# A change to a kernel

A Trainium2 kernel in raw Bass. Each change is traced through the code before it is run; then its result is given, and at the end why.

## The inputs

The reference program's inputs, by name, type and shape:

~~~text
L0_attn_x: float32 [8, 1024, 512]
L0_attn_time_decay: float32 [512]
L0_attn_time_first: float32 [512]
L0_attn_time_mix_k: float32 [1, 1, 512]
L0_attn_time_mix_v: float32 [1, 1, 512]
L0_attn_time_mix_r: float32 [1, 1, 512]
L0_attn_Wk: float32 [512, 512]
L0_attn_Wv: float32 [512, 512]
L0_attn_Wr: float32 [512, 512]
L0_attn_Wo: float32 [512, 512]
L0_ffn_scores: float32 [2048, 8]
L0_ffn_expert_weights: float32 [2048, 2]
L0_ffn_top_experts: int32 [2048, 2]
L0_ffn_w1: float32 [512, 4096]
L0_ffn_w2: float32 [4096, 512]
L0_c: float32 [8, 512]
L0_wmod: float32 [512, 3072]
~~~

## The kernel

This version passes the check below. Parts that the changes do not touch are left out, as marked.

~~~python
from contextlib import ExitStack
import concourse.bass as bass
from concourse import mybir
P = 128
F32 = mybir.dt.float32
F32R = mybir.dt.float32r
ALU = mybir.AluOpType
ACT = mybir.ActivationFunctionType
EPS = 1e-5
LN_EXP_SET = 6
NEG_HUGE = -1e38
GATE_FLOOR = 0.25
B, T, C = 8, 1024, 512
CT = C // P
ST = 512
TT_ = ST // P
STEPS = B * T // ST
NTOK = 2048
FT = 4
FH = 4096
GROUPS = FH // (FT * P)
CHUNKS = NTOK // ST
TOKT = NTOK // P
MK, MV, MR, MO = range(4)
SPLIT = 2
SCALE1, SHIFT1, SCALE2, SHIFT2 = range(4)
def attention(nc, io, per, scratch, out):
    with ExitStack() as ctx:
        def sb(name, shape, dt=F32):
            return ctx.enter_context(nc.sbuf_tensor(name, shape, dt))
        def sem(name):
            return ctx.enter_context(nc.semaphore(name))
        xin = sb("xin", [P, 2, TT_, C])
        xres = sb("xres", [P, TT_, C])
# ... lines 35 to 58 left out
        proj = [ctx.enter_context(nc.psum_tensor(f"proj{m}", [P, 2, ST], F32)) for m in range(3)]
        misc = ctx.enter_context(nc.psum_tensor("misc", [P, 2, ST], F32))
# ... lines 61 to 104 left out
        mod2_rows_ready = sem("mod2_rows_ready")
        mod2_in_psum = sem("mod2_in_psum")
        mod2_ready = sem("mod2_ready")
        wt_in_psum = sem("wt_in_psum")
        wt_hi_ready = sem("wt_hi_ready")
        wt_lo_ready = sem("wt_lo_ready")
        wt_even = sem("wt_even")
        wt_odd = sem("wt_odd")
        x_loaded = [sem("x_loaded0"), sem("x_loaded1")]
        xres_loaded = sem("xres_loaded")
        gate_loaded = sem("gate_loaded")
        out_stored = sem("out_stored")
        mod_ready = sem("mod_ready")
        bn_ready = sem("bn_ready")
        mv_ready = sem("mv_ready")
        lnv_ready = sem("lnv_ready")
        rstd_ready = sem("rstd_ready")
        nmr_ready = sem("nmr_ready")
        xn_ready = sem("xn_ready")
        xnT_in_psum = sem("xnT_in_psum")
        shift_ready = sem("shift_ready")
# ... lines 126 to 155 left out
        logm_ready = sem("logm_ready")
        inv_ready = sem("inv_ready")
        num_ready = sem("num_ready")
        y_ready = sem("y_ready")
        o_in_psum = sem("o_in_psum")
        wo_ready = sem("wo_ready")
        res_ready = sem("res_ready")
        x_rows = io["x"].rearrange("(s t p) c -> s p t c", t=TT_, p=P)
        out_rows = out.rearrange("(s t p) c -> s p t c", t=TT_, p=P)
        block = ctx.enter_context(nc.Block())
        def over_batches(eng, batch):
            batch(0, first=True, last=False)
            with eng.Fori(1, B - 1) as b:
                batch(b, first=False, last=False)
            batch(B - 1, first=False, last=True)
        @block.sync
        def _(sp):
            def load_x(b, h):
                s = b * 2 + h
                sp.dma_start(xin[:, h], x_rows[bass.ds(s, 1)].rearrange("o p t c -> (o p) t c")
                             ).then_inc(x_loaded[h], 16)
            def load_gate(b):
                sp.dma_start(gate[:], scratch["gates"][0, bass.ds(b, 1), :].to_broadcast([P, C])
                             ).then_inc(gate_loaded, 16)
            def residual(step, wait_stored):
                if wait_stored:
                    sp.wait_ge(out_stored, step * 16)
                sp.dma_start(xres[:], x_rows[bass.ds(step, 1)].rearrange("o p t c -> (o p) t c")
                             ).then_inc(xres_loaded, 16)
                sp.wait_ge(res_ready, step * 4 + 4)
                sp.dma_start(out_rows[bass.ds(step, 1)].rearrange("o p t c -> (o p) t c"), xres[:]
                             ).then_inc(out_stored, 16)
            sp.dma_start(c_in, io["c"]).then_inc(c_loaded, 16)
            for i, name in enumerate(("mix_k", "mix_v", "mix_r", "decay", "first")):
                sp.dma_start(chan_rows[i * CT:(i + 1) * CT, :], io[name].rearrange("(c p) -> c p", p=P)
                             ).then_inc(chan_loaded, 16)
            wmod_rows = io["wmod"].rearrange("(k p) n -> p k n", p=P)
            for m, name in enumerate(("Wk", "Wv", "Wr", "Wo")):
                if m == 2:
                    load_x(0, 0)
                    sp.dma_start(wmod1, wmod_rows[:, :, 0:2 * C]).then_inc(wmod1_loaded, 16)
                sp.dma_start(w_raw[m], io[name].rearrange("(t p) c -> p t c", p=P)).then_inc(w_loaded[m], 16)
            load_x(0, 1)
            sp.dma_start(wmod_ga, wmod_rows[:, :, 2 * C:3 * C]).then_inc(wmod_ga_loaded, 16)
# ... lines 200 to 202 left out
            def batch(b, first, left):
                for h in range(2):
                    s = b * 2 + h
                    if first and h == 1:
                        sp.wait_ge(gate_rows_ready, 1)
                        sp.dma_start(scratch["gates"].rearrange("g b c -> b g c"), gate_rows).then_inc(gates_stored, 16)
                        sp.wait_ge(gates_stored, 16)
                        load_gate(b)
                    if not first and h == 0:
                        sp.wait_ge(wo_ready, b * 4)
                        load_gate(b)
                    if left > h:
                        sp.wait_ge(xnT_in_psum, s * 4 + 8)
                        load_x(b + 1 + h, 1 - h)
                    if left == 0 and h == 0:
                        sp.wait_ge(xnT_in_psum, STEPS * 4)
                        sp.dma_start(wmod2.rearrange("p k q c -> p k (q c)"), wmod_rows[:, :, 3 * C:5 * C]
                                     ).then_inc(wmod2_loaded, 16)
                    if not (first and h == 0):
                        residual(s - 1, not first)
            batch(0, True, 2)
            with sp.Fori(1, B - 2) as b:
                batch(b, False, 2)
            batch(B - 2, False, 1)
            batch(B - 1, False, 0)
            step = STEPS - 1
            sp.wait_ge(out_stored, step * 16)
            sp.dma_start(xres[:], x_rows[step]).then_inc(xres_loaded, 16)
            for t in range(TT_):
                sp.wait_ge(res_ready, step * 4 + t + 1)
                sp.dma_start(out_rows[step, :, t], xres[:, t]).then_inc(out_stored, 16)
            sp.wait_ge(out_stored, (step + TT_) * 16)
        @block.gpsimd
        def _(pool):
            pool.memset(per["ident"][:], 0.0).then_inc(ident_zero, 1)
            pool.memset(per["eps"][:], EPS).then_inc(eps_ready, 1)
            pool.wait_ge(ident_zero, 1)
            pool.affine_select(out=per["ident"][:], in_=per["ident"][:], compare_op=ALU.not_equal, fill=1.0, base=0,
                               pattern=[[-1, P]], channel_multiplier=1).then_inc(ident_ready, 1)
        @block.scalar
        def _(act):
            def transposed_weights(m):
                for c in range(0, CT, 1 if m < SPLIT else 2):
                    act.wait_ge(wt_in_psum, 4 * m + c + 1)
                    if m < SPLIT:
                        nc.scalar.activation(per["wT_hi"][:, m, c, :], proj[2][:, c % 2], ACT.Copy
                                             ).then_inc(wt_hi_ready, 1)
                    else:
                        nc.scalar.activation(per["wT"][:, m - SPLIT, c, :], proj[2][:, 0], ACT.Copy
                                             ).then_inc(wt_even, 1)
            def rstd_of(s):
                act.wait_ge(mv_ready, s * 4 + 4)
                nc.scalar.activation(lnv[:], mv[:, :, 1], ACT.Ln, bias=per["eps"][:, 0:1]).then_inc(lnv_ready, 1)
                act.wait_ge(lnv_ready, s + 1)
                nc.scalar.activation(rstd[:], lnv[:], ACT.Exp, scale=-0.5).then_inc(rstd_ready, 1)
            def normalise(s, h):
                act.wait_ge(nmr_ready, s + 1)
                for t in range(TT_):
                    nc.scalar.activation(xin[:, h, t], xin[:, h, t], ACT.Identity, bias=nmr[:, t:t + 1],
                                         scale=rstd[:, t:t + 1]).then_inc(xn_ready, 1)
            def modulate(s, b, cs, first_step):
                act.wait_ge(mod_ready, b + 1)
                act.wait_ge(shift_ready, s + 1)
                if not first_step:
                    act.wait_ge(mixsum_ready, s * 12)
                for c in cs:
                    act.wait_ge(xnT_in_psum, s * 4 + c + 1)
                    nc.scalar.activation(hT[:, c, 1:ST + 1], misc[:, c % 2], ACT.Identity,
                                         bias=mod[:, SHIFT1, c:c + 1], scale=mod[:, SCALE1, c:c + 1]
                                         ).then_inc(hT_ready, 1)
# ... lines 273 to 284 left out
            def mix_leading(s, m, old):
                if old:
                    act.wait_ge(in_psum[m], s * 2)
                for k in range(0, CT, 2):
                    act.wait_ge(mixsum_ready, s * 12 + 4 * m + k + 2)
                    nc.scalar.activation(mix_hi[:, m, k:k + 2], mix[m][:, k:k + 2], ACT.Copy).then_inc(mixhi_ready, 1)
            def evacuate_kv(u, q, m, old):
                act.wait_ge(in_psum[m], u + 1)
                if old and m == 0:
                    act.wait_ge(kp_ready, u)
                if old and m == 1:
                    act.wait_ge(y_ready, u - 1)
                nc.scalar.activation(kb if m == 0 else vb[:, q], proj[m][:], ACT.Copy
                                     ).then_inc(k_ready if m == 0 else v_ready, 1)
            def evacuate_r(u, old):
                act.wait_ge(in_psum[2], u + 1)
                if old:
                    act.wait_ge(logm_ready, u)
                nc.scalar.activation(mb, proj[2][:], ACT.Relu, scale=-1.0).then_inc(m_ready, 1)
                nc.scalar.activation(eb, proj[2][:], ACT.Abs).then_inc(absr_ready, 1)
                act.wait_ge(absr_ready, u + 1)
                nc.scalar.activation(eb, eb, ACT.Exp, scale=-1.0).then_inc(eb_ready, 1)
            def state_weights(u, p):
                act.wait_ge(kp_ready, u + 1)
                for i in range(2):
                    c = 2 * p + i
                    nc.scalar.activation(e1[:, i], kp[:, i], ACT.Relu, bias=per["neg_w"][:, c:c + 1]
                                         ).then_inc(e1_arg, 1)
                    nc.scalar.activation(ha[:, i], kp[:, i], ACT.Relu, bias=per["w"][:, c:c + 1], scale=-1.0
                                         ).then_inc(ha_arg, 1)
                act.wait_ge(e1_arg, u * 2 + 2)
                nc.scalar.activation(e1[:], e1[:], ACT.Exp, scale=-1.0).then_inc(e1_ready, 1)
                act.wait_ge(ha_arg, u * 2 + 2)
                nc.scalar.activation(ha[:], ha[:], ACT.Exp, scale=-1.0).then_inc(ha_ready, 1)
            def output_weights(u, p, old):
                if old:
                    act.wait_ge(y_ready, u)
                for i in range(2):
                    c = 2 * p + i
                    nc.scalar.activation(ga[:, i], kp[:, i], ACT.Relu, bias=per["neg_u"][:, c:c + 1], scale=-1.0
                                         ).then_inc(ga_arg, 1)
                    nc.scalar.activation(gb[:, i], kp[:, i], ACT.Relu, bias=per["chan"][:, 4, c:c + 1]
                                         ).then_inc(gb_arg, 1)
                act.wait_ge(ga_arg, u * 2 + 2)
                nc.scalar.activation(ga[:], ga[:], ACT.Exp, scale=-1.0).then_inc(ga_ready, 1)
                act.wait_ge(gb_arg, u * 2 + 2)
                nc.scalar.activation(gb[:], gb[:], ACT.Exp, scale=-1.0).then_inc(gb_ready, 1)
            def log_den(u):
                act.wait_ge(full_den_ready, u + 1)
                nc.scalar.activation(ga[:], ga[:], ACT.Ln).then_inc(log_ready, 1)
            def inverse(u):
                act.wait_ge(logm_ready, u + 1)
                nc.scalar.activation(ga[:], ga[:], ACT.Exp, scale=-1.0).then_inc(inv_ready, 1)
            act.add_instruction(mybir.InstLoadActFuncSet(name=nc.get_next_instruction_name(),
                                                         act_func_set_id=LN_EXP_SET, ins=[], outs=[]))
            act.wait_ge(cT_in_psum, 1)
            nc.scalar.activation(silu_exp[:], cT_ps, ACT.Exp, scale=-1.0).then_inc(c_exp_ready, 1)
# ... lines 342 to 348 left out
            act.wait_ge(mod_rows_in_psum, 1)
            nc.scalar.activation(mod_rows[:, 0], proj[1][0:B, 0], ACT.Copy).then_inc(mod_rows_ready, 1)
            modulate(0, 0, range(CT), True)
            mixprods(0, 0, range(CT), False)
# ... lines 353 to 364 left out
            def batch(b, first, last):
                for h in range(2):
                    s = b * 2 + h
                    u = b * 4 + 2 * h
                    ahead = not (last and h == 1)
                    nb = b + h
                    behind = not (first and h == 0)
                    if ahead:
                        modulate(s + 1, nb, range(0, 2), False)
                    evacuate_r(u, behind)
                    if ahead:
                        mixprods(s + 1, 0, range(0, 2), True)
                    log_den(u)
                    evacuate_kv(u + 1, 1, 0, True)
                    if ahead:
                        modulate(s + 1, nb, range(2, 4), False)
                    inverse(u)
                    if ahead:
                        mixprods(s + 1, 0, range(2, 4), True)
                    state_weights(u + 1, 1)
                    if ahead:
                        mix_leading(s + 1, 0, True)
                    evacuate_kv(u + 1, 1, 1, behind)
                    if ahead:
                        mixprods(s + 1, 1, range(CT), True)
                    output_weights(u + 1, 1, True)
                    if ahead:
                        mix_leading(s + 1, 1, True)
                    if not last:
                        rstd_of(s + 2)
                    evacuate_r(u + 1, True)
                    if ahead:
                        evacuate_kv(u + 2, 0, 0, True)
                        mixprods(s + 1, 2, range(CT), True)
                    log_den(u + 1)
                    if not last:
                        normalise(s + 2, h)
                    inverse(u + 1)
                    if ahead:
                        state_weights(u + 2, 0)
                        evacuate_kv(u + 2, 0, 1, True)
                        output_weights(u + 2, 0, True)
            over_batches(act, batch)
            for q in range(2):
                act.wait_ge(mod2_rows_in_psum, q + 1)
                nc.scalar.activation(mod2_rows[:, q], proj[0][0:B, q], ACT.Copy).then_inc(mod2_rows_ready, 1)
        @block.tensor
        def _(pe):
            def transposes(s, h, cs, old):
                pe.wait_ge(xn_ready, s * 4 + 4)
                for c in cs:
                    if c >= 2:
                        pe.wait_ge(hT_ready, s * 4 + c - 1)
                    elif old:
                        pe.wait_ge(res_ready, s * 4 - 9 + c)
                    for t in range(TT_):
                        last = nc.tensor.transpose(misc[:, c % 2, t * P:(t + 1) * P], xin[:, h, t, c * P:(c + 1) * P],
                                                   per["ident"][:])
                    last.then_inc(xnT_in_psum, 1)
            def project(s, h, p, u, ms, old):
                for m in ms:
                    if m < SPLIT:
                        pe.wait_ge(mixlo_ready, s * 2 * SPLIT + 2 * m + 2)
                    else:
                        pe.wait_ge(mixsum_ready, s * 12 + 4 * m + 4)
                    if old:
# ... lines 431 to 443 left out
                    last.then_inc(in_psum[m], 1)
            def out_project(s, b, h, ts, ahead):
                pe.wait_ge(wo_ready, b * 4 + 4)
                pe.wait_ge(y_ready, s * 2 + 2)
                for t in ts:
                    if t >= 2:
                        pe.wait_ge(res_ready, s * 4 + t - 1)
                    elif ahead:
                        pe.wait_ge(hT_ready, s * 4 + 8 + t + 3)
                    else:
                        pe.wait_ge(res_ready, s * 4 - 1 + t)
                    for c in range(CT):
                        last = nc.tensor.matmul(misc[:, t % 2], yT[:, h, c, t * P:(t + 1) * P], wo_ga[:, c],
                                                start=(c == 0), stop=(c == CT - 1))
                    last.then_inc(o_in_psum, 1)
            def transpose_weights(m):
                pe.wait_ge(w_loaded[m], 16)
# ... lines 461 to 470 left out
            def modulation(dest, w, col):
                for k in range(CT):
                    last = nc.tensor.matmul(dest, siluT[:, k, :], w[:, k, col * C:(col + 1) * C], start=(k == 0),
                                            stop=(k == CT - 1))
                return last
            def gates():
                pe.wait_ge(hT_ready, 8)
                pe.wait_ge(wmod_ga_loaded, 16)
                modulation(misc[0:B, 0], wmod_ga, 0)
                pe.wait_ge(wmod_gb_loaded, 16)
                modulation(misc[0:B, 1], wmod_gb, 0).then_inc(gates_in_psum, 1)
            pe.wait_ge(ident_ready, 1)
            pe.wait_ge(chan_loaded, 80)
# ... lines 484 to 512 left out
            def batch(b, first, last):
                for h in range(2):
                    s = b * 2 + h
                    u = b * 4 + 2 * h
                    ahead = not (last and h == 1)
                    if ahead:
                        if first:
                            pe.wait_ge(hT_ready, s * 4 + 4)
                        if first and h == 1:
                            pe.wait_ge(gates_taken, 3)
                        transposes(s + 1, 1 - h, range(0, 2), not first)
                    project(s, h, 1, u + 1, range(0, 1), True)
                    if ahead:
                        transposes(s + 1, 1 - h, range(2, 4), not first)
                    project(s, h, 1, u + 1, range(1, 3), True)
                    behind = not (first and h == 0)
                    if behind:
                        out_project(s - 1, b - 1 + h, 1 - h, range(0, 2), ahead)
                    else:
                        gates()
                    if ahead:
                        project(s + 1, 1 - h, 0, u + 2, range(0, 1), True)
                    if behind:
                        out_project(s - 1, b - 1 + h, 1 - h, range(2, 4), ahead)
                    if ahead:
                        project(s + 1, 1 - h, 0, u + 2, range(1, 3), True)
            over_batches(pe, batch)
            pe.wait_ge(wmod2_loaded, 16)
            pe.wait_ge(k_ready, STEPS * 2)
            for q in range(2):
                for k in range(CT):
                    last = nc.tensor.matmul(proj[0][0:B, q], siluT[:, k, :], wmod2[:, k, 1 - q], start=(k == 0),
                                            stop=(k == CT - 1))
                last.then_inc(mod2_rows_in_psum, 1)
            pe.wait_ge(v_ready, STEPS * 2)
            pe.wait_ge(mod2_rows_ready, 2)
            for q in range(2):
# ... lines 550 to 555 left out
        def _(dve):
            def stats(s, h, x_count, ts, old):
                if old:
                    dve.wait_ge(lnv_ready, s)
                dve.wait_ge(x_loaded[h], x_count)
                for t in ts:
                    nc.vector.bn_stats(bn6[:, t], xin[:, h, t]).then_inc(bn_ready, 1)
            def aggregate():
                for t in range(TT_):
                    nc.vector.bn_aggr(mv[:, t], bn6[:, t]).then_inc(mv_ready, 1)
            def neg_mean_rstd(s, old):
                if old:
                    dve.wait_ge(xn_ready, s * 4)
                dve.wait_ge(mv_ready, s * 4 + 4)
                dve.wait_ge(rstd_ready, s + 1)
                nc.vector.scalar_tensor_tensor(out=nmr[:], in0=mv[:, :, 0], scalar=-1.0, in1=rstd[:],
                                               op0=ALU.mult, op1=ALU.mult).then_inc(nmr_ready, 1)
            def shift(s, h, first_step):
                if not first_step:
                    dve.wait_ge(mixsum_ready, s * 12)
                if h == 0:
                    nc.vector.memset(hT[:, :, 0], 0.0).then_inc(shift_ready, 1)
                else:
                    dve.wait_ge(hT_ready, s * 4)
                    nc.vector.tensor_copy(hT[:, :, 0], hT[:, :, ST]).then_inc(shift_ready, 1)
            def batch_mod(b, wait_free):
                if wait_free:
                    dve.wait_ge(hT_ready, b * 8)
                nc.vector.tensor_copy(mod[:], per["modT"][:, bass.ds(b, 1), 0:2, :].rearrange("p o q c -> p (o q) c")
                                      ).then_inc(mod_ready, 1)
            def add_shifted(s, m, cs):
                for c in cs:
                    if m == 0 and c == 0:
                        dve.wait_ge(shift_ready, s + 1)
                    dve.wait_ge(mixprod_ready, s * 12 + 4 * m + c + 1)
                    nc.vector.scalar_tensor_tensor(out=mix[m][:, c], in0=hT[:, c, 0:ST],
                                                   scalar=per["one_less_mix"][:, m, c:c + 1], in1=mix[m][:, c],
                                                   op0=ALU.mult, op1=ALU.add).then_inc(mixsum_ready, 1)
            def mix_rest(s, m, ks):
                for k in ks:
                    dve.wait_ge(mixhi_ready, s * 2 * SPLIT + 2 * m + k // 2 + 1)
                    nc.vector.tensor_tensor(mix_lo[:, m, k:k + 2], mix[m][:, k:k + 2], mix_hi[:, m, k:k + 2],
                                            ALU.subtract).then_inc(mixlo_ready, 1)
            def state_start(u, p, h):
                st = state[:, p]
                if h == 0:
                    nc.vector.memset(st[:, 0, :, 0], NEG_HUGE).then_inc(init_ready, 1)
                    nc.vector.memset(st[:, 1:3, :, 0], 0.0).then_inc(init_ready, 1)
                else:
                    nc.vector.tensor_copy(st[:, 0, :, 0], st[:, 0, :, ST]).then_inc(init_ready, 1)
                    nc.vector.tensor_copy(st[:, 1:3, :, 0], st[:, 1:3, :, ST]).then_inc(init_ready, 1)
            def running_max(u, p):
                st = state[:, p]
                dve.wait_ge(k_ready, u + 1)
                dve.wait_ge(init_ready, u * 2 + 2)
                for i in range(2):
                    c = 2 * p + i
                    nc.vector.tensor_tensor_scan(st[:, 0, i, 1:ST + 1], per["w"][:, c:c + 1].to_broadcast([P, ST]),
                                                 kb[:, i], st[:, 0, i, 0:1], ALU.add, ALU.max
                                                 ).then_inc(max_ready, 1)
                dve.wait_ge(max_ready, u * 2 + 2)
                nc.vector.tensor_tensor(kp[:], kb[:], st[:, 0, :, 0:ST], ALU.subtract).then_inc(kp_ready, 1)
            def denominator_states(u, p):
                st = state[:, p]
                dve.wait_ge(ha_ready, u + 1)
                dve.wait_ge(e1_ready, u + 1)
                for i in range(2):
                    nc.vector.tensor_tensor_scan(st[:, 2, i, 1:ST + 1], e1[:, i], ha[:, i], st[:, 2, i, 0:1],
                                                 ALU.mult, ALU.add).then_inc(den_state, 1)
            def weighted_values(u, q):
                dve.wait_ge(v_ready, u + 1)
                dve.wait_ge(den_state, u * 2 + 2)
                nc.vector.tensor_tensor(ha[:], ha[:], vb[:, q], ALU.mult).then_inc(e2v_ready, 1)
            def numerator_states(u, p):
                st = state[:, p]
                dve.wait_ge(e2v_ready, u + 1)
                for i in range(2):
                    nc.vector.tensor_tensor_scan(st[:, 1, i, 1:ST + 1], e1[:, i], ha[:, i], st[:, 1, i, 0:1],
                                                 ALU.mult, ALU.add).then_inc(num_state, 1)
            def outputs(u, p, q):
                st = state[:, p]
                dve.wait_ge(e2v_ready, u + 1)
                dve.wait_ge(ga_ready, u + 1)
                nc.vector.tensor_tensor(vb[:, q], ga[:], vb[:, q], ALU.mult).then_inc(n2_ready, 1)
                dve.wait_ge(gb_ready, u + 1)
                dve.wait_ge(num_state, u * 2 + 2)
                state_part = gb.rearrange("p (o i) t -> p o i t", o=1).to_broadcast([P, 2, 2, ST])
                nc.vector.tensor_tensor(state_bufs[:], state_part, st[:, 1:3, :, 0:ST], ALU.mult
                                        ).then_inc(state_out, 1)
            def denominator(u):
                dve.wait_ge(state_out, u + 1)
                nc.vector.tensor_tensor(ga[:], ga[:], ha[:], ALU.add).then_inc(den_ready, 1)
            def full_denominator(u, q):
                dve.wait_ge(eb_ready, u + 1)
                dve.wait_ge(den_ready, u + 1)
                nc.vector.scalar_tensor_tensor(out=ga[:], in0=eb, scalar=1.0, in1=ga[:], op0=ALU.add,
                                               op1=ALU.mult).then_inc(full_den_ready, 1)
                dve.wait_ge(n2_ready, u + 1)
                nc.vector.tensor_tensor(vb[:, q], vb[:, q], e1[:], ALU.add).then_inc(num_ready, 1)
            def log_plus_m(u):
                dve.wait_ge(log_ready, u + 1)
                dve.wait_ge(m_ready, u + 1)
                nc.vector.tensor_tensor(ga[:], ga[:], mb, ALU.add).then_inc(logm_ready, 1)
            def output(u, p, q, h, s, wait_free):
                if wait_free:
                    dve.wait_ge(o_in_psum, s * 4 - 4)
                dve.wait_ge(num_ready, u + 1)
                dve.wait_ge(inv_ready, u + 1)
                nc.vector.tensor_tensor(yT[:, h, 2 * p:2 * p + 2], vb[:, q], ga[:], ALU.mult).then_inc(y_ready, 1)
            def gate_projection(b):
                dve.wait_ge(o_in_psum, b * 8)
                dve.wait_ge(gate_loaded, b * 16 + 16)
                for c in range(CT):
                    nc.vector.tensor_tensor(wo_ga[:, c], per["wT"][:, MO - SPLIT, c], gate[:], ALU.mult
                                            ).then_inc(wo_ready, 1)
            def residual(step, ts):
                for t in ts:
                    dve.wait_ge(o_in_psum, step * 4 + t + 1)
                    dve.wait_ge(xres_loaded, step * 16 + 16)
                    nc.vector.tensor_tensor(xres[:, t], misc[:, t % 2], xres[:, t], ALU.add).then_inc(res_ready, 1)
            def transposed_weights(m):
                if m < SPLIT:
                    for c in range(CT):
                        dve.wait_ge(wt_hi_ready, 4 * m + c + 1)
                        nc.vector.tensor_tensor(per["wT_lo"][:, m, c, :], proj[2][:, c % 2], per["wT_hi"][:, m, c, :],
                                                ALU.subtract).then_inc(wt_lo_ready, 1)
                else:
                    for c in range(1, CT, 2):
                        dve.wait_ge(wt_in_psum, 4 * m + c + 1)
                        nc.vector.tensor_copy(per["wT"][:, m - SPLIT, c, :], proj[2][:, 1]).then_inc(wt_odd, 1)
            def modulation_rows(ps, first_row, done):
                for q in range(2):
                    nc.vector.tensor_scalar(per["modT"][:, :, first_row + q, :].rearrange("p b c -> p c b"), ps[:, q],
                                            1.0 - q, None, ALU.add).then_inc(done, 1)
            dve.wait_ge(chan_in_psum, 1)
            nc.vector.tensor_copy(per["chan"][:].rearrange("p i c -> p (i c)"), chan_ps).then_inc(chan_ready, 1)
            dve.wait_ge(c_exp_ready, 1)
            nc.vector.tensor_scalar(silu_den[:], silu_exp[:], 1.0, None, ALU.add).then_inc(silu_step, 1)
            dve.wait_ge(silu_step, 1)
            nc.vector.reciprocal(silu_rec[:], silu_den[:]).then_inc(silu_step, 1)
            dve.wait_ge(silu_step, 2)
            nc.vector.tensor_tensor(siluT[:], cT_ps, silu_rec[:], ALU.mult).then_inc(silu_step, 1)
            dve.wait_ge(chan_ready, 1)
            nc.vector.tensor_scalar(per["one_less_mix"][:], per["chan"][:, 0:3, :], -1.0, 1.0, ALU.mult, ALU.add
                                    ).then_inc(const_ready, 1)
            nc.vector.tensor_scalar(per["neg_u"][:], per["chan"][:, 4, :], -1.0, None, ALU.mult
# ... lines 702 to 731 left out
            def gates():
                dve.wait_ge(gates_in_psum, 1)
                nc.vector.tensor_scalar(gate_rows, misc[0:B], 0.0, 2.0, ALU.is_ge, ALU.mult).then_inc(gates_taken, 1)
                nc.vector.tensor_scalar(gate_abs, misc[0:B], -1.0, None, ALU.mult).then_inc(gates_taken, 1)
                dve.wait_ge(gates_taken, 2)
                nc.vector.scalar_tensor_tensor(out=gate_abs, in0=gate_abs, scalar=GATE_FLOOR, in1=misc[0:B],
                                               op0=ALU.max, op1=ALU.max).then_inc(gates_taken, 1)
                dve.wait_ge(gates_taken, 3)
                nc.vector.scalar_tensor_tensor(out=gate_rows, in0=gate_rows, scalar=1.0, in1=gate_abs,
                                               op0=ALU.subtract, op1=ALU.mult).then_inc(gate_rows_ready, 1)
            def batch(b, first, last):
                for h in range(2):
# ... lines 744 to 755 left out
                    if not last:
                        stats(s + 2, h, b * 16 + 32, range(3, TT_), True)
                    numerator_states(u, 0)
                    outputs(u, 0, 0)
# ... lines 760 to 775 left out
                        aggregate()
                    if ahead:
                        mix_rest(s + 1, 0, (0,))
                    weighted_values(u + 1, 1)
                    if ahead:
                        mix_rest(s + 1, 0, (2,))
                    numerator_states(u + 1, 1)
                    if ahead:
                        add_shifted(s + 1, 1, range(CT))
                    if behind:
                        residual(s - 1, range(0, 2))
                    if ahead:
                        mix_rest(s + 1, 1, (0, 2))
                    if not last:
                        neg_mean_rstd(s + 2, True)
                    outputs(u + 1, 1, 1)
                    if ahead:
                        state_start(u + 2, 0, 1 - h)
                        add_shifted(s + 1, 2, range(0, 1))
                    denominator(u + 1)
                    if ahead:
                        add_shifted(s + 1, 2, range(1, 2))
                    full_denominator(u + 1, 1)
                    if ahead:
                        add_shifted(s + 1, 2, range(2, 4))
                    log_plus_m(u + 1)
                    if ahead:
                        running_max(u + 2, 0)
                    output(u + 1, 1, 1, h, s, not first)
                    if behind:
                        residual(s - 1, range(2, 4))
                    else:
                        gates()
            over_batches(dve, batch)
            dve.wait_ge(mod2_in_psum, 1)
            modulation_rows(mod2_ps, SCALE2, mod2_ready)
            residual(STEPS - 1, range(TT_))
def ffn(nc, io, per, out):
    with ExitStack() as ctx:
        def sb(name, shape, dt=F32):
            return ctx.enter_context(nc.sbuf_tensor(name, shape, dt))
        def sem(name):
            return ctx.enter_context(nc.semaphore(name))
        xT_hi = sb("xT_hi", [P, CT, NTOK], F32R)
        xT_lo = sb("xT_lo", [P, CT, NTOK], F32R)
        w1_hi = sb("w1_hi", [P, 2, CT, FT * P], F32R)
# ... lines 822 to 836 left out
        gate = wraw[:, 0:2]
        x1 = sb("x1", [P, 2, TT_, C])
        up = ctx.enter_context(nc.psum_tensor("up", [P, FT, ST], F32))
        down = ctx.enter_context(nc.psum_tensor("down", [P, TT_, C], F32))
        x_tile_loaded = [sem(f"ffn_x_tile_loaded{t}") for t in range(TT_)]
        x_loaded = [sem(f"ffn_x_loaded{c}") for c in range(CHUNKS)]
        ew_loaded = sem("ew_loaded")
# ... lines 844 to 875 left out
        JOBS = 2 * CHUNKS
        TURNS = GROUPS // 2
        def over_turns(eng, turn):
            turn(0, True, False)
            with eng.Fori(1, TURNS - 1) as it:
                turn(it, False, False)
            turn(TURNS - 1, False, True)
        @block.sync
        def _(sp):
            for t in range(TT_):
                sp.dma_start(y[:, t], rows[:, t]).then_inc(x_tile_loaded[t], 16)
            sp.dma_start(wraw[:], w_rows[0][0]).then_inc(wraw_loaded[0], 16)
            for c in range(1, CHUNKS):
                sp.dma_start(y[:, 4 * c:4 * c + 4], rows[:, 4 * c:4 * c + 4]).then_inc(x_loaded[c], 16)
            sp.wait_ge(wlo_ready[0], 2)
            sp.dma_start(wraw[:], w_rows[1][0]).then_inc(wraw_loaded[1], 16)
            sp.dma_start(ew[:], io["ew"].rearrange("(n p) k -> p n k", p=P)).then_inc(ew_loaded, 16)
            with sp.Fori(1, GROUPS) as g:
                for i in range(2):
                    if i == 0:
                        sp.wait_ge(wlo_ready[1], g * 2)
                    else:
                        sp.wait_ge(wlo_ready[0], g * 2 + 2)
                    sp.dma_start(wraw[:], w_rows[i][bass.ds(g, 1)].rearrange("o p c n -> (o p) c n")
                                 ).then_inc(wraw_loaded[i], 16)
            for c in range(2):
                sp.dma_start(x1[:, c], rows[:, 4 * c:4 * c + 4]).then_inc(x1_loaded[c], 16)
            sp.wait_ge(wlo_ready[1], GROUPS * 2)
            for b in range(2):
                sp.dma_start(gate[:, b], per["gates"][1, b:b + 1, :].to_broadcast([P, C])).then_inc(gates_loaded, 16)
            for n in range(TOKT):
                sp.wait_ge(sum_ready, n + 1)
                sp.dma_start(rows[:, n], y[:, n]).then_inc(final_stored, 16)
                if n == 3 or n == 7:
                    c = n // 4 + 2
                    sp.dma_start(x1[:, c % 2], rows[:, 4 * c:4 * c + 4]).then_inc(x1_loaded[c % 2], 16)
            sp.wait_ge(final_stored, TOKT * 16)
        @block.scalar
        def _(act):
            def split_weights(g, q, i):
                act.wait_ge(wraw_loaded[i], g * 16 + 16)
                for k in range(2):
                    nc.scalar.activation(w_hi[i][:, q, 2 * k:2 * k + 2], wraw[:, 2 * k:2 * k + 2], ACT.Copy
                                         ).then_inc(whi_ready[i], 1)
            def gelu(job, q, raw_used, half_used):
                for f in range(FT):
                    act.wait_ge(h_in_psum, job * 4 + f + 1)
                    if raw_used or f >= 2:
                        act.wait_ge(hlo_ready, job * 4 - 1 + f)
                    nc.scalar.activation(h_raw[:, f % 2], up[:, f], ACT.Gelu_apprx_tanh).then_inc(gelu_ready, 1)
                    act.wait_ge(gelu_ready, job * 4 + f + 1)
                    if f == 0 and half_used:
                        act.wait_ge(y_in_psum, job * 4 - 4)
                    nc.scalar.activation(h_hi[:, q, f], h_raw[:, f % 2], ACT.Copy).then_inc(hhi_ready, 1)
            def chunk_rstd(c):
                ts = slice(4 * c, 4 * c + 4)
                act.wait_ge(mv_ready, 4 * c + 4)
                nc.scalar.activation(lnv[:, ts], mv[:, ts, 1], ACT.Ln, bias=per["eps"][:, 0:1]).then_inc(lnv_ready, 1)
                act.wait_ge(lnv_ready, c + 1)
                nc.scalar.activation(rstd[:, ts], lnv[:, ts], ACT.Exp, scale=-0.5).then_inc(rstd_ready, 1)
            def chunk_normalise(c):
                act.wait_ge(nmr_ready, c + 1)
                for t in range(4 * c, 4 * c + 4):
                    nc.scalar.activation(y[:, t], y[:, t], ACT.Identity, bias=nmr[:, t:t + 1], scale=rstd[:, t:t + 1]
                                         ).then_inc(xn_ready, 1)
# ... lines 941 to 969 left out
            def turn(it, first, last):
                for j in range(JOBS):
                    job = it * JOBS + j
                    if not (last and j == JOBS - 1):
                        gelu(job + 1, (j + 1) % 2, True, not (first and j == 0))
                    if j % CHUNKS in (1, 2) and not (last and j > CHUNKS):
                        g = it * 2 + j // CHUNKS
                        if j % CHUNKS == 1 and not (first and j == 1):
                            act.wait_ge(y_in_psum, g * 16)
                        split_weights(g + 1, (j // CHUNKS + 1) % 2, j % CHUNKS - 1)
            over_turns(act, turn)
        @block.gpsimd
        def _(pool):
            for c in range(CHUNKS):
                pool.wait_ge(xnT_in_psum, 4 * c + 4)
                pool.memset(y[:, 4 * c:4 * c + 4], 0.0).then_inc(zero_ready, 1)
        @block.tensor
        def _(pe):
            def first_product(job, g, q, chunk, fs, prologue, group0):
                pe.wait_ge(wlo_ready[0], g * 2 + 2)
                for f in fs:
                    if not prologue:
                        pe.wait_ge(gelu_ready, job * 4 - 3 + f)
                    ft, ts = slice(f * P, (f + 1) * P), slice(chunk * ST, (chunk + 1) * ST)
                    for c in range(CT):
                        if group0 and f == fs[0]:
                            pe.wait_ge(xlo_ready, 4 * chunk + c + 1)
                        hi, lo = w1_hi[:, q, c, ft], w1_lo[:, q, c, ft]
                        nc.tensor.matmul(up[:, f], hi, xT_hi[:, c, ts], start=(c == 0), stop=False)
                        nc.tensor.matmul(up[:, f], hi, xT_lo[:, c, ts], start=False, stop=False)
                        last = nc.tensor.matmul(up[:, f], lo, xT_hi[:, c, ts], start=False, stop=(c == CT - 1))
                    last.then_inc(h_in_psum, 1)
            def second_product(job, g, q, hq, old):
                pe.wait_ge(hlo_ready, job * 4 + 4)
                pe.wait_ge(wlo_ready[1], g * 2 + 2)
                for t in range(TT_):
                    if old:
                        pe.wait_ge(y_ready, job * 4 - 3 + t)
                    else:
                        pe.wait_ge(xT_ready, 4 * CHUNKS)
                    ts = slice(t * P, (t + 1) * P)
                    for f in range(FT):
                        hi, lo = h_hi[:, hq, f, ts], h_lo[:, hq, f, ts]
                        nc.tensor.matmul(down[:, t], hi, w2_hi[:, q, f], start=(f == 0), stop=False)
                        nc.tensor.matmul(down[:, t], hi, w2_lo[:, q, f], start=False, stop=False)
                        last = nc.tensor.matmul(down[:, t], lo, w2_hi[:, q, f], start=False, stop=(f == FT - 1))
                    last.then_inc(y_in_psum, 1)
            def chunk_transposes(c):
                if c < 2:
                    pe.wait_ge(xn_ready, 4 * c + 4)
                else:
                    pe.wait_ge(xn_late_ready, 4 * c - 4)
                for k in range(CT):
                    if c >= 1:
                        pe.wait_ge(xT_ready, 4 * c - 3 + k)
                    for t in range(TT_):
                        last = nc.tensor.transpose(down[:, k, t * P:(t + 1) * P], y[:, 4 * c + t, k * P:(k + 1) * P],
                                                   per["ident"][:])
                    last.then_inc(xnT_in_psum, 1)
            chunk_transposes(0)
            first_product(0, 0, 0, 0, range(0, 2), True, True)
            chunk_transposes(1)
            first_product(0, 0, 0, 0, range(2, 4), True, True)
            first_product(1, 0, 0, 1, range(0, 1), False, True)
            chunk_transposes(2)
            first_product(1, 0, 0, 1, range(1, 3), False, True)
            chunk_transposes(3)
            first_product(1, 0, 0, 1, range(3, 4), False, True)
            def turn(it, first, last):
                for j in range(JOBS):
                    job = it * JOBS + j
                    n = j + 1
                    if not (first and j == 0 or last and j == JOBS - 1):
                        first_product(job + 1, it * 2 + n // CHUNKS, (n // CHUNKS) % 2, n % CHUNKS, range(FT), False,
                                      first and n < CHUNKS)
                    second_product(job, it * 2 + j // CHUNKS, j // CHUNKS, j % 2, not (first and j == 0))
            over_turns(pe, turn)
        @block.vector
        def _(dve):
            def split_rest(g, q, i):
                for k in range(2):
                    dve.wait_ge(whi_ready[i], g * 2 + k + 1)
                    nc.vector.tensor_tensor(w_lo[i][:, q, 2 * k:2 * k + 2], wraw[:, 2 * k:2 * k + 2],
                                            w_hi[i][:, q, 2 * k:2 * k + 2], ALU.subtract
                                            ).then_inc(wlo_ready[i], 1)
            def h_rest(job, q, half_used):
                for f in range(FT):
                    dve.wait_ge(hhi_ready, job * 4 + f + 1)
                    if f == 0 and half_used:
                        dve.wait_ge(y_in_psum, job * 4 - 4)
                    nc.vector.tensor_tensor(h_lo[:, q, f], h_raw[:, f % 2], h_hi[:, q, f], ALU.subtract
                                            ).then_inc(hlo_ready, 1)
            def accumulate(job, chunk, old):
                for t in range(TT_):
                    n = chunk * TT_ + t
                    dve.wait_ge(y_in_psum, job * 4 + t + 1)
                    if old:
                        dve.wait_ge(y_ready, job * 4 - 4 * CHUNKS + t + 1)
                    nc.vector.tensor_tensor(y[:, n], down[:, t], y[:, n], ALU.add).then_inc(y_ready, 1)
            def chunk_stats(c):
                for t in range(4 * c, 4 * c + 4):
                    dve.wait_ge(x_loaded[c] if c else x_tile_loaded[t], 16)
                    nc.vector.bn_stats(bn6[:, t], y[:, t]).then_inc(bn_ready, 1)
                for t in range(4 * c, 4 * c + 4):
                    dve.wait_ge(bn_ready, t + 1)
                    nc.vector.bn_aggr(mv[:, t], bn6[:, t]).then_inc(mv_ready, 1)
            def chunk_neg_mean_rstd(c):
                ts = slice(4 * c, 4 * c + 4)
                dve.wait_ge(mv_ready, 4 * c + 4)
                dve.wait_ge(rstd_ready, c + 1)
                nc.vector.scalar_tensor_tensor(out=nmr[:, ts], in0=mv[:, ts, 0], scalar=-1.0, in1=rstd[:, ts],
                                               op0=ALU.mult, op1=ALU.mult).then_inc(nmr_ready, 1)
            def chunk_normalise(c):
                dve.wait_ge(nmr_ready, c + 1)
                for t in range(4 * c, 4 * c + 4):
                    nc.vector.tensor_scalar(y[:, t], y[:, t], rstd[:, t:t + 1], nmr[:, t:t + 1], ALU.mult, ALU.add
                                            ).then_inc(xn_late_ready, 1)
            def chunk_rest(c):
                for k in range(CT):
                    dve.wait_ge(xhi_ready, 4 * c + k + 1)
                    cs = slice(c * ST, (c + 1) * ST)
                    nc.vector.tensor_tensor(xT_lo[:, k, cs], h_raw[:, k % 2], xT_hi[:, k, cs], ALU.subtract
                                            ).then_inc(xlo_ready, 1)
# ... lines 1093 to 1109 left out
            dve.wait_ge(ew_loaded, 16)
            nc.vector.tensor_tensor(wsum[:], ew[:, :, 0], ew[:, :, 1], ALU.add).then_inc(wsum_ready, 1)
            dve.wait_ge(zero_ready, CHUNKS)
            def finish(chunk):
# ... lines 1114 to 1136 left out
def adaln_rwkv_ffn(nc, io, out):
    with ExitStack() as ctx:
        def sb(name, shape, dt=F32):
            return ctx.enter_context(nc.sbuf_tensor(name, shape, dt))
        scratch = {"gates": nc.dram_tensor("gates", (2, B, C), F32, kind="Internal").ap()}
# ... lines 1142 to 1153 left out
        with ExitStack() as attention_only:
            for name, count, dt in (("wT", 4 - SPLIT, F32), ("wT_hi", SPLIT, F32R), ("wT_lo", SPLIT, F32R)):
                per[name] = attention_only.enter_context(nc.sbuf_tensor(name, [P, count, CT, C], dt))
            attention(nc, io, per, scratch, out)
        ffn(nc, io, per, out)
_INS = {
# ... lines 1160 to 1164 left out
def kernel(**inputs):
# ... lines 1166 to 1170 left out
    arrays, io = {}, {}
    for name, short in _INS.items():
# ... lines 1173 to 1178 left out
        io[short] = nc.dram_tensor(f"in_{short}", a.shape, _mybir.dt.from_np(a.dtype), kind="ExternalInput").ap()
    out = nc.dram_tensor("out_0", (B * T, C), _mybir.dt.float32, kind="ExternalOutput").ap()
# ... lines 1181 to 1184 left out
~~~

## The check

Each version is built for the chip and then run in the instruction-level simulator with its race detector on. The run must end, and the outputs must be finite and agree with the reference within bounds. A version can fail by a data race, a semaphore race, a deadlock, NaN or inf, wrong values, a read of memory that it has not written, or a refusal by the build. The simulator fills memory that was never written with NaN and refuses most reads of bytes that still belong to an earlier tile.

## Change 1, to the kernel above

~~~diff
--- before.py
+++ after.py
@@ -111,9 +111,9 @@
         wt_even = sem("wt_even")
         wt_odd = sem("wt_odd")
         x_loaded = [sem("x_loaded0"), sem("x_loaded1")]
-        xres_loaded = sem("xres_loaded")
+        x_copied = sem("x_copied")
         gate_loaded = sem("gate_loaded")
-        out_stored = sem("out_stored")
+        out_stored = [sem("out_stored0"), sem("out_stored1")]
         mod_ready = sem("mod_ready")
         bn_ready = sem("bn_ready")
         mv_ready = sem("mv_ready")
@@ -162,6 +162,8 @@
         res_ready = sem("res_ready")
         x_rows = io["x"].rearrange("(s t p) c -> s p t c", t=TT_, p=P)
         out_rows = out.rearrange("(s t p) c -> s p t c", t=TT_, p=P)
+        x_tokens = io["x"].rearrange("(s n) c -> s n c", n=ST)
+        out_tokens = out.rearrange("(s n) c -> s n c", n=ST)
         block = ctx.enter_context(nc.Block())
         def over_batches(eng, batch):
             batch(0, first=True, last=False)
@@ -177,14 +179,8 @@
             def load_gate(b):
                 sp.dma_start(gate[:], scratch["gates"][0, bass.ds(b, 1), :].to_broadcast([P, C])
                              ).then_inc(gate_loaded, 16)
-            def residual(step, wait_stored):
-                if wait_stored:
-                    sp.wait_ge(out_stored, step * 16)
-                sp.dma_start(xres[:], x_rows[bass.ds(step, 1)].rearrange("o p t c -> (o p) t c")
-                             ).then_inc(xres_loaded, 16)
-                sp.wait_ge(res_ready, step * 4 + 4)
-                sp.dma_start(out_rows[bass.ds(step, 1)].rearrange("o p t c -> (o p) t c"), xres[:]
-                             ).then_inc(out_stored, 16)
+            def residual(step):
+                sp.dma_start(out_tokens[bass.ds(step, 1)], x_tokens[bass.ds(step, 1)]).then_inc(x_copied, 16)
             sp.dma_start(c_in, io["c"]).then_inc(c_loaded, 16)
             for i, name in enumerate(("mix_k", "mix_v", "mix_r", "decay", "first")):
                 sp.dma_start(chan_rows[i * CT:(i + 1) * CT, :], io[name].rearrange("(c p) -> c p", p=P)
@@ -219,19 +215,13 @@
                         sp.dma_start(wmod2.rearrange("p k q c -> p k (q c)"), wmod_rows[:, :, 3 * C:5 * C]
                                      ).then_inc(wmod2_loaded, 16)
                     if not (first and h == 0):
-                        residual(s - 1, not first)
+                        residual(s - 1)
             batch(0, True, 2)
             with sp.Fori(1, B - 2) as b:
                 batch(b, False, 2)
             batch(B - 2, False, 1)
             batch(B - 1, False, 0)
-            step = STEPS - 1
-            sp.wait_ge(out_stored, step * 16)
-            sp.dma_start(xres[:], x_rows[step]).then_inc(xres_loaded, 16)
-            for t in range(TT_):
-                sp.wait_ge(res_ready, step * 4 + t + 1)
-                sp.dma_start(out_rows[step, :, t], xres[:, t]).then_inc(out_stored, 16)
-            sp.wait_ge(out_stored, (step + TT_) * 16)
+            residual(STEPS - 1)
         @block.gpsimd
         def _(pool):
             pool.memset(per["ident"][:], 0.0).then_inc(ident_zero, 1)
@@ -239,6 +229,21 @@
             pool.wait_ge(ident_zero, 1)
             pool.affine_select(out=per["ident"][:], in_=per["ident"][:], compare_op=ALU.not_equal, fill=1.0, base=0,
                                pattern=[[-1, P]], channel_multiplier=1).then_inc(ident_ready, 1)
+            def add_to_out(step):
+                pool.wait_ge(x_copied, step * 16 + 16)
+                for t in range(0, TT_, 2):
+                    pool.wait_ge(res_ready, step * 4 + t + 2)
+                    pool.dma_start(out_rows[bass.ds(step, 1), :, t:t + 2].rearrange("o p t c -> (o p) t c"),
+                                   xres[:, t:t + 2], accum_op=ALU.add).then_inc(out_stored[t // 2], 16)
+            with pool.Fori(0, STEPS - 1) as step:
+                add_to_out(step)
+            step = STEPS - 1
+            pool.wait_ge(x_copied, step * 16 + 16)
+            for t in range(TT_):
+                pool.wait_ge(res_ready, step * 4 + t + 1)
+                pool.dma_start(out_rows[step, :, t], xres[:, t], accum_op=ALU.add).then_inc(out_stored[t // 2], 16)
+            for half in range(2):
+                pool.wait_ge(out_stored[half], (step + 2) * 16)
         @block.scalar
         def _(act):
             def transposed_weights(m):
@@ -329,6 +334,12 @@
                 nc.scalar.activation(ga[:], ga[:], ACT.Exp, scale=-1.0).then_inc(ga_ready, 1)
                 act.wait_ge(gb_arg, u * 2 + 2)
                 nc.scalar.activation(gb[:], gb[:], ACT.Exp, scale=-1.0).then_inc(gb_ready, 1)
+            def attended(step, ts):
+                for t in ts:
+                    act.wait_ge(o_in_psum, step * 4 + t + 1)
+                    if t % 2 == 0:
+                        act.wait_ge(out_stored[t // 2], step * 16)
+                    nc.scalar.activation(xres[:, t], misc[:, t % 2], ACT.Copy).then_inc(res_ready, 1)
             def log_den(u):
                 act.wait_ge(full_den_ready, u + 1)
                 nc.scalar.activation(ga[:], ga[:], ACT.Ln).then_inc(log_ready, 1)
@@ -390,6 +401,8 @@
                     output_weights(u + 1, 1, True)
                     if ahead:
                         mix_leading(s + 1, 1, True)
+                    if behind:
+                        attended(s - 1, range(0, 2))
                     if not last:
                         rstd_of(s + 2)
                     evacuate_r(u + 1, True)
@@ -404,10 +417,13 @@
                         state_weights(u + 2, 0)
                         evacuate_kv(u + 2, 0, 1, True)
                         output_weights(u + 2, 0, True)
+                    if behind:
+                        attended(s - 1, range(2, 4))
             over_batches(act, batch)
             for q in range(2):
                 act.wait_ge(mod2_rows_in_psum, q + 1)
                 nc.scalar.activation(mod2_rows[:, q], proj[0][0:B, q], ACT.Copy).then_inc(mod2_rows_ready, 1)
+            attended(STEPS - 1, range(TT_))
         @block.tensor
         def _(pe):
             def transposes(s, h, cs, old):
@@ -668,11 +684,6 @@
                 for c in range(CT):
                     nc.vector.tensor_tensor(wo_ga[:, c], per["wT"][:, MO - SPLIT, c], gate[:], ALU.mult
                                             ).then_inc(wo_ready, 1)
-            def residual(step, ts):
-                for t in ts:
-                    dve.wait_ge(o_in_psum, step * 4 + t + 1)
-                    dve.wait_ge(xres_loaded, step * 16 + 16)
-                    nc.vector.tensor_tensor(xres[:, t], misc[:, t % 2], xres[:, t], ALU.add).then_inc(res_ready, 1)
             def transposed_weights(m):
                 if m < SPLIT:
                     for c in range(CT):
@@ -782,8 +793,6 @@
                     numerator_states(u + 1, 1)
                     if ahead:
                         add_shifted(s + 1, 1, range(CT))
-                    if behind:
-                        residual(s - 1, range(0, 2))
                     if ahead:
                         mix_rest(s + 1, 1, (0, 2))
                     if not last:
@@ -802,14 +811,11 @@
                     if ahead:
                         running_max(u + 2, 0)
                     output(u + 1, 1, 1, h, s, not first)
-                    if behind:
-                        residual(s - 1, range(2, 4))
-                    else:
+                    if not behind:
                         gates()
             over_batches(dve, batch)
             dve.wait_ge(mod2_in_psum, 1)
             modulation_rows(mod2_ps, SCALE2, mod2_ready)
-            residual(STEPS - 1, range(TT_))
 def ffn(nc, io, per, out):
     with ExitStack() as ctx:
         def sb(name, shape, dt=F32):
~~~

### Trace

1. The diff, in order.
- Semaphores: `xres_loaded` becomes `x_copied`; `out_stored` becomes a list of two.
- New DRAM views `x_tokens` and `out_tokens`, one 512-token step per first index.
- SP `residual(step)` becomes a DRAM-to-DRAM copy of x into out, incrementing `x_copied` by 16, with no wait. The call and the tail lose `wait_stored`, the stores and the last wait.
- Pool gains `add_to_out`: accumulating DMAs from `xres` to out, a loop over steps 0 to 14, a last step in four pieces, and closing waits.
- ACT gains `attended`, copying `misc` to `xres` and incrementing `res_ready`, called at three places.
- DVE loses `residual` and its calls; `gates()` stays under `if not behind`.

2. Operands. `xres[:, t]` is [P, C] in SBUF, and `misc[:, t % 2]` is [P, ST] in PSUM; both are 512 fp32 wide. ACT may read PSUM and write SBUF. The accumulating DMA is issued from Pool, with an fp32 source and destination. The Trainium skill's DMA page ties accumulate during DMA to SWDGE, which Pool is. `out_rows[bass.ds(step,1), :, t:t+2].rearrange("o p t c -> (o p) t c")` gives [P, 2, C], matching `xres[:, t:t + 2]`. The two token views both give [1, ST, C]. These operands are legal.

3. Does the ACT move deadlock? In the body for step s, `attended(s - 1, range(0, 2))` follows `mix_leading(s + 1, 1, True)` and precedes `evacuate_r(u + 1)`. PE reaches `out_project(s-1, 0..1)` after `project(s, h, 1, u+1, range(1, 3))`. That projection's inputs come from the mixing for step s, done a step earlier, and its proj banks are emptied by earlier ACT evacuations, as far as the printed lines show. `out_project` waits for `hT_ready >= (s-1)*4+8+t+3`, at most 4s+8, that is all four chunks of s+1; `modulate(s + 1, nb, range(2, 4))` precedes `attended` on ACT. It also waits for `y_ready >= 2s`, an output of the previous step. No circle.

4. The second call, `attended(s - 1, range(2, 4))`, ends the body. Before it ACT needs `in_psum[1]` of u+2, which PE produces after `out_project(..., range(2, 4))`. That waits for `res_ready >= (s-1)*4 + t - 1`, so 4(s-1)+1 and 4(s-1)+2, both given by the first call. PE then goes on to s+2's transposes, wanting `res_ready >= 4(s+2)-9+c`: 4s-1 and 4s. The second call supplies them, and `modulate(s+2)` comes after it on ACT. For the last body, `out_project(14)` wants 55 and 56, supplied by step 13. This closes too.

5. Is `xres` reused safely? `attended(step)` waits at t=0 for `out_stored[0] >= step*16` and at t=2 for `out_stored[1] >= step*16`. Each half receives one increment of 16 per step for steps 0 to 14. At step 1 the value 16 means the add of step 0's half has landed. Can the add of step 1 supply part of that count? Pool issues it only after `res_ready >= 4*1 + t + 2`, which ACT gives after that very wait. So each half's semaphore has one DMA in flight, and the count is unambiguous. In the last step two DMAs share each half, but the only remaining wait is `(15+2)*16 = 272`, which equals 15*16+32, the total. This closes.

6. Is `misc` free before PE overwrites it? `res_ready` still counts one per t, four per step, in the same order. Transposes and projections wait on the same numbers, now signalled by ACT's PSUM read on completion. The gates branch still reads `misc` on DVE in the first half-step. This closes.

7. `x_copied`: which increments can meet Pool's `pool.wait_ge(x_copied, step * 16 + 16)`? SP increments by 16 per copy and never waits on `x_copied`. The old `residual` waited for `out_stored >= step*16` before loading, and for `res_ready` before storing, so one load was in flight. That wait has gone, and the single semaphore remains. Is there an ordering through other waits?

8. Trips by hand. Body s=1 waits for `xnT_in_psum >= 12` and issues copy 0. Body s=2 waits for `wo_ready >= 4`, then `xnT_in_psum >= 16`, and issues copy 1. Value 16 is step 3's transposes, which needed `res_ready >= 4`, so `attended(0)` is done. But `attended(0)` waits only for `out_stored >= 0`, so nothing says that copy 0 landed or that Pool passed its wait for 16. Copies 0 and 1 may therefore both be in flight by the printed waits.

9. A middle trip, s=8: `xnT_in_psum >= 40`, step 9's transposes, needed `res_ready >= 28`, so `attended(6)` is done. It saw `out_stored >= 96`, so the adds through step 5 landed, and thus copies through 5. Copy 7 is issued now, and copy 6 has no proof of completion. The chain lags by one copy.

10. The end is plainer. In `batch(B - 2, False, 1)`, h=0 has s=12 and `left > 0`, so it waits and issues copy 11. At h=1, s=13: `left > h` is 1 > 1, false; `left == 0` is false; so `residual(12)` follows `residual(11)` with no wait at all. In `batch(7, False, 0)`, h=0 waits for 64 and issues copy 13. Then h=1 issues copy 14 at once, and `residual(15)` comes directly after it. Copies 13, 14 and 15 are back to back on one queue and one semaphore.

11. Does the one queue order them? The Trainium skill's DMA page says completion is not FIFO per issuing engine. It also says that two DMAs in flight sharing a semaphore let the wait for the earlier one pass on the later one's engine increments. For step 13 Pool waits for 13*16+16 = 224. With copies through 12 landed the value is 208; the remaining 16 can come partly from copy 13 and partly from copy 14. Nothing makes copy 14 start after that wait. The passing code gives `x_loaded`, `w_loaded` and `x_tile_loaded` one semaphore for each DMA that may overlap; here that is missing.

12. Consequence for data: if the wait passes early, the accumulate of step 13 can touch rows of out that the copy has not finished writing, and the plain write can erase the sum. The copies and adds of different steps touch disjoint rows. So the data conflict follows from the ambiguous semaphore, not from an absent wait.

13. SP no longer waits at its end for the copies, but Pool's final `x_copied >= 256` counts all sixteen, and its two waits of 272 cover the adds. Whatever follows the block in out is covered if the block end joins the engines. Lines left out in DVE `batch` and PE's tail do not bear on `x_copied`, which SP and Pool own entirely in printed code.

14. Weighing: the operands, the ACT order and the `out_stored` halves hold. The fault is `x_copied`, shared by unordered copies whose intermediate counts Pool waits on. It is present in the program order on every schedule at copies 11/12 and 13/14/15, and possible from copies 0/1 onward. The forecast is that the race detector reports a semaphore race on `x_copied`, ahead of any data race or wrong value.

Verdict before the run: it fails with a semaphore race (chance of passing: 8 in 100).

### Result

The version failed with a semaphore race.

~~~text
SemaphoreRace: SP (I-115) increments semaphore 139:x_copied from 16 to 32 and is not ordered after Pool (I-8113)'s wait for it >= 16, which can be met by SP (I-77) (incremented it to 16) and also by this update: on hardware the wait may pass after either.
~~~

## Trying a fix

Step 8 found this fault: SP's I-77 is copy 0, I-115 is copy 1, and Pool's I-8113 is step 0's wait for 16. Each copy needs its predecessor's full count before it is issued; a wait inside `residual` supplies that at every call, including those of step 10.

~~~diff
--- before.py
+++ after.py
@@ -181,4 +181,5 @@
                              ).then_inc(gate_loaded, 16)
             def residual(step):
+                sp.wait_ge(x_copied, step * 16)
                 sp.dma_start(out_tokens[bass.ds(step, 1)], x_tokens[bass.ds(step, 1)]).then_inc(x_copied, 16)
             sp.dma_start(c_in, io["c"]).then_inc(c_loaded, 16)
~~~

Before copy n SP now waits for n*16, the total of copies 0 to n-1. Its increment is therefore ordered after every increment that Pool's earlier wait counts. The wait depends only on copies already issued, so it adds no circle. The remaining risk is a second fault that the first report hid, in the accumulating DMAs or in left-out lines that relied on the old residual order; the halves of `out_stored` recount correctly. Chance of passing: 84 in 100.

The patched version passed the check.

The pass confirms that `sp.wait_ge(x_copied, step * 16)` closes the reported race, and no fault that it hid appeared; the patched version was not run on a chip. It cures the fault and keeps the change, giving up the overlap of one copy with the next. "Each copy needs its predecessor's full count" is too strong: separate semaphores for copies in flight would also do.

## Why change 1 failed

The rule is in the message and in the Trainium skill's DMA page: an intermediate count is sound only if no later increment can help meet the wait. An increment ordered after those that the wait counted cannot. On a chip, an accumulate could start before its copy landed, and the plain write could then erase it (not run). Before the change, `residual`'s waits on `out_stored` and `res_ready` gave that order.

The trace in hindsight. The forecast was right. Steps 7 and 8 decided it, and both hold; the late copies of step 10 stood under the same fault. Step 14 calls the early pair only "possible" and stresses the late ones; the report came at the early pair. The result settles the doubt over `x_copied`. The pass of the patched version, with the same `attended` and the same `out_stored` increments, supports steps 3 to 6 for the simulator only. Steps 3 and 13 lean lightly on left-out lines. Step 9 goes too far in one point: that the adds through step 5 landed does not prove that the copies through 5 did, since Pool's wait for 96 on `x_copied` could itself be met in part by copy 6.

To carry over. When a change drops the waits between DMAs that share one counting semaphore, check for each intermediate wait that the next DMA is issued only after that wait has passed, or after the increments it counts have all arrived; one issuing queue provides neither.
